# A change to a kernel

A Trainium2 kernel in raw Bass. Each change is traced through the code before it is run; then its result is given, and at the end why.

## The inputs

From the reference program:

~~~python
kernel_name = 'mk_hybrid_d1_jaxref_r8_3db85a'
~~~

The reference program's inputs, by name, type and shape:

~~~text
L0_attn_a_x: float32 [4, 1024, 128]
L0_attn_a_W_in: float32 [128, 512]
L0_attn_a_conv_w: float32 [256, 4]
L0_attn_a_conv_b: float32 [256]
L0_attn_a_W_x: float32 [256, 96]
L0_attn_a_W_dt: float32 [64, 256]
L0_attn_a_b_dt: float32 [256]
L0_attn_a_A_log: float32 [256, 16]
L0_attn_a_D: float32 [256]
L0_attn_a_W_out: float32 [256, 128]
L0_attn_b_Wq: float32 [128, 128]
L0_attn_b_bq: float32 [128]
L0_attn_b_Wk: float32 [128, 128]
L0_attn_b_bk: float32 [128]
L0_attn_b_Wv: float32 [128, 128]
L0_attn_b_bv: float32 [128]
L0_attn_b_Wo: float32 [128, 128]
L0_attn_b_bo: float32 [128]
L0_attn_b_pos_emb: float32 [1, 8, 125]
L0_ffn_weight: float32 [128, 128]
L0_ffn_aux_weight1: float32 [128, 128]
L0_ffn_aux_weight2: float32 [128, 128]
L0_ffn_bias: float32 [128]
~~~

## The kernel

This version passes the check below. Parts that the changes do not touch are left out, as marked.

~~~python
import concourse.bass as bass
from concourse import mybir
from contextlib import ExitStack
F32 = mybir.dt.float32
ALU = mybir.AluOpType
ACT = mybir.ActivationFunctionType
AX = mybir.AxisListType
def build_hybrid_block(nc, x, W_in, conv_wT, conv_b, W_x, W_dt, b_dt, A_log, D, W_out,
                       Wq, bq, Wk, bk, Wv, bv, Wo, bo, pos_emb,
                       ffn_wT, ffn_a1, ffn_a2, ffn_b, out):
    P = 128
    NB, L, DM = x.shape
    TT = L // P
    DT = W_out.shape[0] // P
    DI = DT * P
    NS = A_log.shape[1]
    TAPS = conv_wT.shape[0]
    R = W_dt.shape[0]
    XD = R + 2 * NS
    HALF = 512
    TPH = HALF // P
    NH = 16
    HD = DM // NH
    SCALE = 1.0 / HD ** 0.5
    EPS = 1e-5
    NKNOT = NB + 1
    PW = NKNOT * NH
    SP_CAP = 30.0
    xf = x.rearrange("s (j p) c -> p s j c", p=P)
    of = out.rearrange("s (j p) c -> p s j c", p=P)
    c_scratch = nc.dram_tensor("c_scratch", [NB, NS, L], F32).ap()
    ctx = ExitStack()
    with ctx:
        def sb(name, shape, scope=ctx):
            return scope.enter_context(nc.sbuf_tensor(name, shape, F32))
        def ps(name, shape):
            return ctx.enter_context(nc.psum_tensor(name, shape, F32))
        def sem(name):
            return ctx.enter_context(nc.semaphore(name))
        ident = sb("ident", [P, P])
        ones_row = sb("ones_row", [1, P])
        head_mask = sb("head_mask", [P, NH])
        neg_half = sb("neg_half", [P, TT])
        w_in = sb("w_in", [P, 2 * DI])
        conv_w_all = sb("conv_w_all", [P, TAPS, DI])
        w_tap = sb("w_tap", [P, TAPS, DI])
        conv_bias = sb("conv_bias", [P, DT])
        w_x = sb("w_x", [P, DT, XD])
        w_dt = sb("w_dt", [R, DI])
        dt_bias = sb("dt_bias", [P, DT])
        a_log = sb("a_log", [P, DT * NS])
        a_exp = sb("a_exp", [P, DT * NS])
        a_neg = sb("a_neg", [P, DT * NS])
        d_col = sb("d_col", [P, DT])
        d_diag = sb("d_diag", [P, DT, P])
        w_out = sb("w_out", [P, DT, DM])
        w_q = sb("w_q", [P, DM])
        w_k = sb("w_k", [P, DM])
        w_v = sb("w_v", [P, DM])
        bq_col = sb("bq_col", [P, 1])
# ... lines 61 to 71 left out
        f_w = sb("f_w", [P, DM])
        f_brow = sb("f_brow", [1, TPH, DM])
        xs = sb("xs", [P, NB * L])
        mamba = ExitStack()
        x_in = sb("x_in", [P, TT, P], mamba)
        x_res = sb("x_res", [P, TT, P], mamba)
        stats = sb("stats", [P, 2, TT, 6], mamba)
        mv = sb("mv", [P, 2, TT, 2], mamba)
        var_eps = sb("var_eps", [P, 2, TT], mamba)
        rstd = sb("rstd", [P, 2, TT], mamba)
        xn = sb("xn", [P, 2, TT, P], mamba)
        xnT = sb("xnT", [P, TAPS - 1 + L], mamba)
        hT = sb("hT", [P, L], mamba)
        u = sb("u", [P, DT, L], mamba)
        gate = sb("gate", [P, 2 * DT * L], mamba)
        yg = sb("yg", [P, DT, L], mamba)
        xdbl = sb("xdbl", [XD, L], mamba)
        b_tok = sb("b_tok", [P, 2 * TT * NS], mamba)
        z_exp = sb("z_exp", [P, DT, L], mamba)
        delta = sb("delta", [P, 2 * DT * L], mamba)
        duT = sb("duT", [P, 2 * TT * DI], mamba)
        ffn_t = sb("ffn_t", [P, 2, HALF], mamba)
        NDA, NC = 2, 4
        dA = sb("dA", [P, NDA, DT, L], mamba)
        duB = sb("duB", [P, 2, TPH, DI], mamba)
        h = sb("h", [P, 4, HALF], mamba)
        hC = sb("hC", [P, 4, HALF], mamba)
        c_all = sb("c_all", [P, NC, L], mamba)
        mamba.close()
        xa = sb("xa", [P, NB, P])
        c_stats = sb("c_stats", [P, 2, NB, 6])
        c_mv = sb("c_mv", [P, 2, NB, 2])
        c_ve = sb("c_ve", [P, 2, NB])
        c_rstd = sb("c_rstd", [P, 2, NB])
        xn3 = sb("xn3", [P, NB, P])
        xn4 = sb("xn4", [P, NB, P])
        xT3 = sb("xT3", [P, NB * P])
        xT4 = sb("xT4", [P, NB * P])
        qT = sb("qT", [P, NB, P])
        kT = sb("kT", [P, NB, P])
        vt = sb("vt", [P, NB * DM])
        pk = sb("pk", [P, NB, NKNOT, NH])
# ... lines 114 to 126 left out
        ob = sb("ob", [P, NB * P])
        p_y = ps("p_y", [P, DT, 2, HALF])
        p_tr = ps("p_tr", [P, 2, HALF])
        p_a = ps("p_a", [P, 2, HALF])
        s_xin, s_xres, s_out = sem("x_in_loaded"), sem("x_res_loaded"), sem("out_stored")
        s_w1, s_w2 = sem("mamba_weights"), sem("other_weights")
        s_mask = sem("masks_step")
        s_cst = sem("constants_ready")
# ... lines 135 to 144 left out
        s_u, s_gate = sem("u_ready"), sem("gate_ready")
        s_duB, s_tr, s_dA, s_scan, s_hC, s_sum = sem("duB_ready"), sem("tr_ready"), sem("dA_ready"), sem("scan_done"), sem("hC_ready"), sem("sum_done")
        s_yg = sem("y_gated")
        s_x2 = sem("x2_ready")
        s_stage3 = sem("attn_constants_step")
        c_xa, c_bn = sem("attn_x_loaded"), sem("attn_bn_stats_done")
        c_var = [sem("attn_var3"), sem("attn_var4")]
        c_vep = [sem("attn_ve3"), sem("attn_ve4")]
        c_rs = [sem("attn_rstd3"), sem("attn_rstd4")]
        c_xn = [sem("attn_xn3"), sem("attn_xn4")]
        c_bnd = [sem("attn_bn3"), sem("attn_bn4")]
        c_t1, c_t2, c_t3 = sem("x_turned"), sem("o_turned"), sem("x3_turned")
        c_e1, c_e2, c_e3 = sem("xT3_ready"), sem("oT_ready"), sem("xT4_ready")
        c_proj, c_qk, c_p, c_vp, c_prod, c_L = sem("qkv_projected"), sem("qkT_ready"), sem("p_projected"), sem("v_p_ready"), sem("qk_products"), sem("scores_ready")
        c_th, c_lgp, c_sub, c_exp, c_step = sem("gates_tanh"), sem("scores_read"), sem("logits_ready"), sem("exp_ready"), sem("attention_step")
        c_pvd, c_o, c_wo, c_x3, c_ffn, c_tanh, c_out = sem("pv_products"), sem("o_ready"), sem("wo_ready"), sem("x3_ready"), sem("ffn_ready"), sem("ffn_tanh"), sem("out_tile")
        SCAN0, TR0, HC0, SUM0, YG0 = 8, 4, 16, 4, 2
        block = ctx.enter_context(nc.Block())
        NU = 4 * NS
        A_JOBS = ["xnT0", "xnT1", "conv0", "conv1", "conv2", "conv3", "xdbl0", "xdbl1", "bt0", "bt1",
                  "z0", "z1", "z2", "z3", "gate0", "gate1", "gate2", "gate3", "duT0", "duT1", "duT2", "duT3"]
        D_JOBS = ["out0", "out1", "hT0", "hT1", "ffn0", "ffn1"]
        BOTH = ["out0", "out1", "xnT0", "xnT1", "conv0", "conv1", "conv2", "conv3", "hT0", "hT1", "ffn0", "ffn1"] + A_JOBS[6:]
        def turn_of(b):
            if isinstance(b, int):
                if b == -1:
                    return b, 0, A_JOBS, 0
                if b == 0:
                    return b, len(A_JOBS), A_JOBS, len(A_JOBS) // 2
                if b >= NB - 1:
                    before = 2 * len(A_JOBS) + (NB - 2) * len(BOTH) + (b - NB + 1) * len(D_JOBS)
                    return b, before, D_JOBS, before // 2
            return (b, b * len(BOTH) + 2 * len(A_JOBS) - len(BOTH), BOTH,
                    b * (len(BOTH) // 2) + len(A_JOBS) - len(BOTH) // 2)
        def bank_of(turn, job):
            return turn[2].index(job) % 2
        def wait_full(eng, turn, job):
            eng.wait_ge(s_full, turn[1] + turn[2].index(job) + 1)
        def empty_count(turn, job):
            k = turn[2].index(job)
            return turn[3] + k // 2 + 2
        def wait_emptied(eng, turn, job):
            eng.wait_ge(s_empty[bank_of(turn, job)], empty_count(turn, job))
        def cut(t, start, n):
            return t[:, start:start + n] if isinstance(start, int) else t[:, bass.ds(start, n)]
        def side(b, size):
            return (b % 2) * size
        def xcols(b, c):
            return cut(xs, b * L + c * HALF, HALF)
        def x_at(j):
            v = xs[:, :].rearrange("p (s j c) -> p s j c", s=NB, c=P)
            return v[:, :, j, :] if isinstance(j, int) else v[:, :, bass.ds(j, 1), :].rearrange("p s j c -> p (s j) c")
        AT = {"out0": (1, 2), "out1": (3, 4), "xnT0": (6,), "xnT1": (7,),
              "conv0": (9, 10, 11, 12), "conv1": (13, 14, 15, 16), "conv2": (17, 18, 19, 20), "conv3": (21, 22, 23, 24),
              "hT0": (25,), "hT1": (26,), "ffn0": (27, 28), "ffn1": (29, 30), "xdbl0": (31, 32), "xdbl1": (33, 34),
              "bt0": (36,), "bt1": (37,), "z0": (38,), "z1": (39,), "z2": (41,), "z3": (42,),
              "gate0": (44,), "gate1": (45,), "gate2": (47,), "gate3": (48,), "duT0": (52,), "duT1": (53,), "duT2": (55,), "duT3": (56,),
              "yg": 1, "ln1": 0, "norm1": (4, 5), "x1": (3, 5), "ln2": 8, "norm2": (12, 13), "x2": (30, 32),
              "silu": 26, "zmin": 43, "exp": 44, "delta": 47, "du": (48, 49)}
        NW1 = 12
        NW2 = 3 + TPH + 4 + 3 + NB + NH
        @block.sync
        def _(sp):
            sp.dma_start(x_in[:, :, :], xf[:, 0]).then_inc(s_xin, 16)
            sp.dma_start(w_in[:, :], W_in).then_inc(s_w1, 16)
            sp.dma_start(conv_w_all[:, :, :], conv_wT.partition_broadcast(P)).then_inc(s_w1, 16)
            sp.dma_start(w_x[:, :, :], W_x.rearrange("(t p) n -> p t n", p=P)).then_inc(s_w1, 16)
            sp.dma_start(w_dt[:, :], W_dt).then_inc(s_w1, 16)
            def load_x_in(b):
                sp.dma_start(x_in[:, :, :], xf[:, b] if isinstance(b, int) else
                             xf[:, bass.ds(b, 1)].rearrange("p s j c -> p (s j) c")).then_inc(s_xin, 16)
            def load_x_res(b):
                sp.dma_start(x_res[:, :, :], xf[:, b] if isinstance(b, int) else
                             xf[:, bass.ds(b, 1)].rearrange("p s j c -> p (s j) c")).then_inc(s_xres, 16)
            def store_c(turn):
                b = turn[0] + 1
                wait_emptied(sp, turn, "xdbl0")
                wait_emptied(sp, turn, "xdbl1")
                sp.dma_start(c_scratch[b] if isinstance(b, int) else c_scratch[bass.ds(b, 1)].rearrange("b n t -> (b n) t"),
                             xdbl[R + NS:XD, :]).then_inc(s_cst_dram, 16)
            def sp_turn(b):
                turn = turn_of(b)
                sp.wait_ge(s_cst_dram, 16 * b + 16)
                sp.nop(nofuse=True)
                for i in range(NS):
                    sp.wait_ge(s_hC, (b * NS + i - NC + 1) * 4 + HC0)
                    row = (c_scratch[b, i, :] if isinstance(b, int) else
                           c_scratch[bass.ds(b, 1), i, :].rearrange("b t -> (b t)"))
                    sp.dma_start(c_all[:, i % NC, :], row.partition_broadcast(P)).then_inc(s_cld[i % NC], 16)
                    if i == 6 and turn[2] is not D_JOBS and not (isinstance(b, int) and b + 2 >= NB):
                        sp.wait_ge(s_xn[0], 2 * b + 4)
                        load_x_in(b + 2)
                    if i == 12 and turn[2] is not D_JOBS:
                        store_c(turn)
                    if i == 14 and not (isinstance(b, int) and b == 0):
                        sp.wait_ge(s_x2, 2 * b)
                        load_x_res(b)
            load_x_res(0)
            sp.wait_ge(s_xn[0], 2)
            load_x_in(1)
            store_c(turn_of(-1))
            for b in range(NB):
                sp_turn(b)
            def load_x(j):
                sp.dma_start(xa[:, :, :], x_at(j)).then_inc(c_xa, 16)
            def store(j):
                sp.wait_ge(c_out, j + 1)
                sp.dma_start(of[:, :, j, :] if isinstance(j, int) else of[:, :, bass.ds(j, 1), :].rearrange("p s j c -> p (s j) c"),
                             ob[:, :].rearrange("p (s c) -> p s c", c=P)).then_inc(s_out, 16)
            sp.wait_ge(s_x2, 2 * NB)
            load_x(0)
            sp.wait_ge(c_xn[0], 1)
            load_x(1)
            with sp.Fori(1, TT - 1) as j:
                sp.wait_ge(c_xn[0], j + 1)
                load_x(j + 1)
                store(j - 1)
            store(TT - 2)
            store(TT - 1)
            sp.wait_ge(s_out, 16 * TT)
        @block.gpsimd
        def _(pool):
            pool.memset(ident[:, :], 0.0).then_inc(s_mask, 1)
            pool.memset(head_mask[:, :], 1.0).then_inc(s_mask, 1)
            pool.memset(ones_row[:, :], 1.0)
# ... lines 270 to 279 left out
            pool.wait_ge(s_cst, 3)
            pool.memset(hC[:, 0, 0:1], 0.0).then_inc(s_hC, HC0)
            def rstd_of(a, b):
                pool.wait_ge(s_var[a], b + 1)
                pool.nop(nofuse=True)
                pool.tensor_scalar(var_eps[:, a, :], mv[:, a, :, 1], EPS, None, ALU.add).then_inc(s_ve[a], 1)
                pool.wait_ge(s_ve[a], b + 1)
                pool.nop(nofuse=True)
                pool.tensor_tensor(rstd[:, a, :], var_eps[:, a, :], neg_half[:, :], ALU.pow).then_inc(s_rstd[a], 1)
            def times_u(b, dt):
                pool.wait_ge(s_delta, b * DT + dt + 1)
                pool.tensor_tensor(z_exp[:, dt, :], cut(delta, side(b, DT * L) + dt * L, L), u[:, dt, :], ALU.mult
                                   ).then_inc(s_du, 1)
            def add_ffn(turn, c):
                wait_emptied(pool, turn, f"ffn{c}")
                pool.tensor_tensor(xcols(turn[0] - 1, c), x_res[:, c * TPH:(c + 1) * TPH, :].rearrange("p j c -> p (j c)"),
                                   ffn_t[:, c, :], ALU.add).then_inc(s_x2, 1)
            def pool_turn(b):
                turn = turn_of(b)
                prepare, end = turn[2] is not D_JOBS, turn[2] is not A_JOBS
                for ku in range(NU):
                    i, k = ku // 4, ku % 4
                    half = k // 2
                    if k == 0:
                        pool.wait_ge(s_cld[i % NC], 16 * (b * (NS // NC) + i // NC) + 16)
                    pool.wait_ge(s_scan, b * NU + ku + 1 + SCAN0)
                    pool.wait_ge(s_sum, b * NU + ku - 3 + SUM0)
                    pool.tensor_tensor(hC[:, k, :], h[:, k, :], c_all[:, i % NC, half * HALF:(half + 1) * HALF],
                                       ALU.mult).then_inc(s_hC, 1)
# ... lines 309 to 330 left out
            def attn_rstd(a, j):
                pool.wait_ge(c_var[a], j + 1)
                pool.nop(nofuse=True)
                pool.tensor_scalar(c_ve[:, a, :], c_mv[:, a, :, 1], EPS, None, ALU.add).then_inc(c_vep[a], 1)
                pool.wait_ge(c_vep[a], j + 1)
                pool.nop(nofuse=True)
                pool.tensor_tensor(c_rstd[:, a, :], c_ve[:, a, :], neg_half[:, 0:NB], ALU.pow).then_inc(c_rs[a], 1)
            def products(j, first=False):
                pool.wait_ge(c_qk, j + 1)
                if not first:
                    pool.wait_ge(c_L, j)
                pool.tensor_tensor(qk[:, :, :, :], qT[:, :, :].unsqueeze(2).to_broadcast([P, NB, NB, P]),
                                   kT[:, :, :].unsqueeze(1).to_broadcast([P, NB, NB, P]), ALU.mult).then_inc(c_prod, 1)
            def finish(j, first=False):
                pool.wait_ge(c_tanh, j + 1)
                if not first:
                    pool.wait_ge(s_out, 16 * j)
                pool.tensor_tensor(ob[:, :], x3[:, :], ft[:, :], ALU.add).then_inc(c_out, 1)
# ... lines 349 to 366 left out
        def _(act):
            for dt in range(DT):
                act.dma_start(conv_bias[:, dt:dt + 1], conv_b[dt * P:(dt + 1) * P].rearrange("(p a) -> p a", a=1)).then_inc(s_w1, 16)
            for dt in range(DT):
                act.dma_start(dt_bias[:, dt:dt + 1], b_dt[dt * P:(dt + 1) * P].rearrange("(p a) -> p a", a=1)).then_inc(s_w1, 16)
            act.dma_start(a_log[:, :].rearrange("p (t n) -> p t n", n=NS), A_log.rearrange("(t p) n -> p t n", p=P)).then_inc(s_w1, 16)
            for dt in range(DT):
                act.dma_start(d_col[:, dt:dt + 1], D[dt * P:(dt + 1) * P].rearrange("(p a) -> p a", a=1)).then_inc(s_w1, 16)
            act.dma_start(w_out[:, :, :], W_out.rearrange("(t p) n -> p t n", p=P)).then_inc(s_w1, 16)
            act.dma_start(f_wT[:, :], ffn_wT).then_inc(s_w2, 16)
            act.dma_start(f_a1[:, :], ffn_a1).then_inc(s_w2, 16)
# ... lines 378 to 386 left out
            for hd in range(NH):
                act.dma_start(emb[hd * HD:(hd + 1) * HD, :], pos_emb[0, :, 0:NKNOT]).then_inc(s_w2, 16)
            act.wait_ge(s_w1, 16 * NW1)
            nc.scalar.activation(a_exp[:, :], a_log[:, :], ACT.Exp).then_inc(s_aexp, 1)
            def settle(b):
                if not isinstance(b, int):
                    act.nop(nofuse=True)
            def take_out(turn, job, dst, func, **kw):
                bank = bank_of(turn, job)
                wait_full(act, turn, job)
                if job[:2] in ("ga", "bt", "du"):
                    settle(turn[0])
                src = p_a[:, bank, :]
                if job[:2] == "bt":
                    src = src.rearrange("p (t n) -> p t n", n=P)[:, :, R:R + NS]
                nc.scalar.activation(dst, src, func, **kw).then_inc(s_empty[bank], 1)
            def xnT_out(turn, c):
                take_out(turn, f"xnT{c}", xnT[:, TAPS - 1 + c * HALF:TAPS - 1 + (c + 1) * HALF], ACT.Copy)
            def conv_out(turn, k):
                c, dt = k // 2, k % 2
                take_out(turn, f"conv{k}", u[:, dt, c * HALF:(c + 1) * HALF], ACT.Identity, bias=conv_bias[:, dt:dt + 1])
            def gate_out(turn, k):
                c, dt = k // 2, k % 2
                take_out(turn, f"gate{k}", cut(gate, side(turn[0] + 1, DT * L) + dt * L + c * HALF, HALF), ACT.Copy)
            def bt_out(turn, c):
                take_out(turn, f"bt{c}", cut(b_tok, side(turn[0] + 1, TT * NS) + c * TPH * NS, TPH * NS
                                             ).rearrange("p (t n) -> p t n", n=NS), ACT.Copy)
            def duT_out(turn, k):
                take_out(turn, f"duT{k}", cut(duT, side(turn[0] + 1, TT * DI) + 2 * k * DI, 2 * DI), ACT.Copy)
            def hT_out(turn, c):
                take_out(turn, f"hT{c}", hT[:, c * HALF:(c + 1) * HALF], ACT.Copy)
            def ffn_out_half(turn, c):
                take_out(turn, f"ffn{c}", ffn_t[:, c, :], ACT.Tanh)
            def silu_u(turn):
                for dt in range(DT):
                    if dt == 0:
                        for k in range(4):
                            wait_emptied(act, turn, f"conv{k}")
                    nc.scalar.activation(u[:, dt, :], u[:, dt, :], ACT.Silu).then_inc(s_u, 1)
            def silu_gate(turn):
                b = turn[0]
                before = turn_of(b - 1) if isinstance(b, int) else None
                for dt in range(DT):
                    if dt == 0:
                        if before is not None:
                            wait_emptied(act, before, "gate2")
                            wait_emptied(act, before, "gate3")
                        else:
                            act.wait_ge(s_empty[0], turn[3] - 1)
                            act.wait_ge(s_empty[1], turn[3] - 1)
                        settle(b)
                    gc = cut(gate, side(b, DT * L) + dt * L, L)
                    nc.scalar.activation(gc, gc, ACT.Silu).then_inc(s_gate, 1)
            def softplus(b):
                for dt in range(DT):
                    act.wait_ge(s_zmin, b * DT + dt + 1)
                    nc.scalar.activation(z_exp[:, dt, :], z_exp[:, dt, :], ACT.Exp).then_inc(s_zexp, 1)
                for dt in range(DT):
                    act.wait_ge(s_zexp, b * DT + dt + 1)
                    nc.scalar.activation(z_exp[:, dt, :], z_exp[:, dt, :], ACT.Ln, bias=1.0).then_inc(s_zln, 1)
            def act_turn(b):
                turn = turn_of(b)
                prepare, end = turn[2] is not D_JOBS, turn[2] is not A_JOBS
                def spread(i, half):
                    act.wait_ge(s_tr, b * NU + i * 4 + 2 * half - 2 + TR0)
                    settle(b)
                    for t in range(TPH):
                        last = nc.scalar.activation(duB[:, half, t, :], cut(duT, side(b, TT * DI) + (half * TPH + t) * DI, DI), ACT.Copy,
                                                    scale=cut(b_tok, side(b, TT * NS) + (half * TPH + t) * NS + i, 1))
                    last.then_inc(s_duB, 1)
                def pieces(since, until):
                    def due(at):
                        return since < at <= until
                    if end:
                        for c in range(2):
                            if due(AT[f"hT{c}"][-1] + 1):
                                hT_out(turn, c)
                            if due(AT[f"ffn{c}"][-1] + 1):
                                ffn_out_half(turn, c)
                    if prepare:
                        for c in range(2):
                            if due(AT[f"xnT{c}"][-1] + 1):
                                xnT_out(turn, c)
                        for k in range(4):
                            if due(AT[f"conv{k}"][-1] + 1):
                                conv_out(turn, k)
                    if due(AT["silu"]):
                        if prepare:
                            silu_u(turn)
                        silu_gate(turn)
                    if prepare:
                        for c in range(2):
                            if due(AT[f"bt{c}"][-1] + 1):
                                bt_out(turn, c)
                        if due(AT["exp"]):
                            softplus(b + 1)
                        for k in range(4):
                            if due(AT[f"gate{k}"][-1] + 1):
                                gate_out(turn, k)
                        for k in range(4):
                            if due(AT[f"duT{k}"][-1] + 1):
                                duT_out(turn, k)
                for i in range(NS):
                    spread(i, 0)
                    pieces(4 * i - 6 if i else -99, 4 * i - 5)
                    act.wait_ge(s_scan, b * NU + (i - 1) * 4 + SCAN0)
                    settle(b)
                    for dt in range(DT):
                        nc.scalar.activation(dA[:, i % NDA, dt, :], cut(delta, side(b, DT * L) + dt * L, L), ACT.Exp,
                                             scale=a_neg[:, dt * NS + i:dt * NS + i + 1]).then_inc(s_dA, 1)
                    pieces(4 * i - 5, 4 * i - 4)
                    spread(i, 1)
                    pieces(4 * i - 4, 4 * i - 2)
                pieces(4 * NS - 6, 99)
                if prepare:
                    wait_emptied(act, turn, "duT2")
                    wait_emptied(act, turn, "duT3")
                    settle(b)
            start = turn_of(-1)
# ... lines 506 to 515 left out
            for k in range(4):
                duT_out(start, k)
            wait_emptied(act, start, "duT2")
            wait_emptied(act, start, "duT3")
            act_turn(0)
            with act.Fori(1, NB - 1) as b:
# ... lines 522 to 527 left out
            def exps(j):
                act.wait_ge(c_sub, j + 1)
                nc.scalar.activation(lg[:, :, :, :], lg[:, :, :, :], ACT.Exp).then_inc(c_exp, 1)
            def turned(full, dst, done, j):
                act.wait_ge(full, j + 1)
                nc.scalar.activation(dst[:, :], p_tr[:, 1, :], ACT.Copy).then_inc(done, 1)
            def qk_out(j):
                act.wait_ge(c_proj, j + 1)
                nc.scalar.activation(qT[:, :, :].rearrange("p s t -> p (s t)"), p_y[:, 0, 0, :], ACT.Identity, bias=bq_col[:, :])
                nc.scalar.activation(kT[:, :, :].rearrange("p s t -> p (s t)"), p_y[:, 0, 1, :], ACT.Identity, bias=bk_col[:, :]
                                     ).then_inc(c_qk, 1)
            def vp_out(j):
                act.wait_ge(c_p, j + 1)
                nc.scalar.activation(vt[:, :], p_y[:, 1, 0, :], ACT.Copy)
                nc.scalar.activation(pk[:, :, :, :].rearrange("p s m h -> p (s m h)"), p_y[:, 1, 1, 0:NB * PW], ACT.Copy
                                     ).then_inc(c_vp, 1)
            def gates(j):
                act.wait_ge(c_L, j + 1)
                nc.scalar.activation(g[:, :, :, :].rearrange("p s t h -> p (s t h)"), p_tr[:, 0, 0:NB * NB * NH], ACT.Tanh,
                                     scale=0.5 * SCALE).then_inc(c_th, 1)
            def ffn_out(j, first=False):
                act.wait_ge(c_ffn, j + 1)
                if not first:
                    act.wait_ge(c_out, j)
                nc.scalar.activation(ft[:, :], p_a[:, 1, :], ACT.Tanh).then_inc(c_tanh, 1)
# ... lines 553 to 564 left out
                    gates(j + 1)
            turned(c_t1, xT3, c_e1, 0)
            qk_out(0)
            vp_out(0)
            gates(0)
            act_step(0, first=True)
            act_step(1, second=True)
            with act.Fori(2, TT - 1) as j:
                act_step(j)
            act_step(TT - 1, last=True)
            turned(c_t3, xT4, c_e3, TT - 1)
            ffn_out(TT - 1)
        @block.vector
        def _(dve):
            dve.wait_ge(s_w1, 16 * NW1)
            nc.vector.tensor_tensor(w_tap[:, :, :], conv_w_all[:, :, :],
                                    w_in[:, 0:DI].unsqueeze(1).to_broadcast([P, TAPS, DI]), ALU.mult)
            dve.wait_ge(s_aexp, 1)
            nc.vector.tensor_scalar(a_neg[:, :], a_exp[:, :], -1.0, None, ALU.mult)
            dve.wait_ge(s_cst, 3)
            for dt in range(DT):
                nc.vector.tensor_scalar(d_diag[:, dt, :], ident[:, :], d_col[:, dt:dt + 1], None, ALU.mult)
            nc.vector.memset(stats[:, 0, 0:1], 0.0).then_inc(s_prep, 1)
            dve.wait_ge(s_prep, 1)
            nc.vector.memset(stats[:, 0, 0:1], 0.0).then_inc(s_scan, SCAN0)
            dve.wait_ge(s_pprep, 1)
            nc.vector.tensor_copy(f_pT[:, :], p_tr[:, 0, 0:DM]).then_inc(s_prep, 1)
            dve.wait_ge(s_pprep, 2)
            nc.vector.tensor_copy(f_w[:, :], p_tr[:, 1, 0:DM]).then_inc(s_prep, 1)
            dve.wait_ge(s_w2, 16 * NW2)
            nc.vector.tensor_copy(emb_step[:, 0:1], emb[:, 0:1])
# ... lines 596 to 602 left out
            def ln_stats(a, xb, b, part):
                for j in range(part * TPH, (part + 1) * TPH):
                    last = nc.vector.bn_stats(stats[:, a, j, :], xb[:, j, :])
                if part:
# ... lines 607 to 612 left out
            def ln_norm(a, xb, b, c):
                if c == 0:
                    dve.wait_ge(s_rstd[a], b + 1)
                for j in range(c * TPH, (c + 1) * TPH):
                    last = nc.vector.tensor_scalar(xn[:, a, j, :], xb[:, j, :], mv[:, a, j, 0:1], rstd[:, a, j:j + 1],
                                                   ALU.subtract, ALU.mult)
                last.then_inc(s_xn[a], 1)
            def ln1_stats(b, part):
                if part == 0:
                    dve.wait_ge(s_xin, 16 * b + 16)
                    dve.nop(nofuse=True)
                ln_stats(0, x_in, b, part)
            def ln2_stats(turn, part):
                if part == 0:
                    for c in range(2):
                        wait_emptied(dve, turn, f"out{c}")
                    dve.nop(nofuse=True)
                ln_stats(1, x_res, turn[0] - 1, part)
            def xdbl_out(turn, c):
                bank = bank_of(turn, f"xdbl{c}")
                wait_full(dve, turn, f"xdbl{c}")
                nc.vector.tensor_copy(xdbl[:, c * HALF:(c + 1) * HALF], p_a[0:XD, bank, :]).then_inc(s_empty[bank], 1)
            def z_out(turn, k):
                c, dt = k // 2, k % 2
                bank = bank_of(turn, f"z{k}")
                wait_full(dve, turn, f"z{k}")
                nc.vector.tensor_scalar(cut(delta, side(turn[0] + 1, DT * L) + dt * L + c * HALF, HALF), p_a[:, bank, :],
                                        dt_bias[:, dt:dt + 1], None, ALU.add).then_inc(s_empty[bank], 1)
            def z_min(turn):
                for k in range(2, 4):
                    wait_emptied(dve, turn, f"z{k}")
                for dt in range(DT):
                    nc.vector.tensor_scalar(z_exp[:, dt, :], cut(delta, side(turn[0] + 1, DT * L) + dt * L, L), SP_CAP, None,
                                            ALU.min).then_inc(s_zmin, 1)
            def z_max(b, dt):
                dve.wait_ge(s_zln, b * DT + dt + 1)
                d = cut(delta, side(b, DT * L) + dt * L, L)
                nc.vector.tensor_tensor(d, d, z_exp[:, dt, :], ALU.max).then_inc(s_delta, 1)
            def gate_y(b):
                dve.wait_ge(s_sum, b * NU + NU + SUM0)
                dve.wait_ge(s_gate, b * DT + DT)
                for dt in range(DT):
                    nc.vector.tensor_tensor(yg[:, dt, :], p_y[:, dt, :, :].rearrange("p a t -> p (a t)"),
                                            cut(gate, side(b, DT * L) + dt * L, L), ALU.mult).then_inc(s_yg, 1)
            def add_out(turn, c):
                b = turn[0] - 1
                bank = bank_of(turn, f"out{c}")
                if c == 0:
                    dve.wait_ge(s_xres, 16 * b + 16)
                wait_full(dve, turn, f"out{c}")
                xh = x_res[:, c * TPH:(c + 1) * TPH, :].rearrange("p j c -> p (j c)")
                nc.vector.tensor_tensor(xh, p_a[:, bank, :], xh, ALU.add).then_inc(s_empty[bank], 1)
            def dve_turn(b):
                turn = turn_of(b)
                prepare, end = turn[2] is not D_JOBS, turn[2] is not A_JOBS
                for ku in range(NU):
                    i, k = ku // 4, ku % 4
                    half, dt = k // 2, k % 2
                    if half == 0:
                        dve.wait_ge(s_dA, (b * NS + i) * DT + dt + 1)
                    dve.wait_ge(s_tr, b * NU + ku + 1 + TR0)
                    dve.wait_ge(s_hC, b * NU + ku - 3 + HC0)
                    dve.wait_ge(s_scan, b * NU + ku - 1 + SCAN0)
                    nc.vector.tensor_tensor_scan(h[:, k, :], dA[:, i % NDA, dt, half * HALF:(half + 1) * HALF],
                                                 p_tr[:, k % 2, :],
                                                 0.0 if half == 0 else h[:, dt, HALF - 1:HALF],
                                                 ALU.mult, ALU.add).then_inc(s_scan, 1)
                    if end:
                        if ku == AT["yg"]:
                            gate_y(b - 1)
                        for c in range(2):
                            if ku == AT["x1"][c]:
                                add_out(turn, c)
                            if ku == AT["ln2"] + c:
                                ln2_stats(turn, c)
                            if ku == AT["norm2"][c]:
                                ln_norm(1, x_res, b - 1, c)
                    if prepare:
                        for c in range(2):
                            if ku == AT["ln1"] + c:
                                ln1_stats(b + 1, c)
                            if ku == AT["norm1"][c]:
                                ln_norm(0, x_in, b + 1, c)
                            if ku == AT[f"xdbl{c}"][-1] + 1:
                                xdbl_out(turn, c)
                        for j in range(4):
                            if ku == AT[f"z{j}"][-1] + 1:
                                z_out(turn, j)
                        if ku == AT["zmin"]:
                            z_min(turn)
                        for dt in range(DT):
                            if ku == AT["delta"] + dt:
                                z_max(b + 1, dt)
            start = turn_of(-1)
            for c in range(2):
                ln1_stats(0, c)
            for c in range(2):
                ln_norm(0, x_in, 0, c)
            for c in range(2):
                xdbl_out(start, c)
            for k in range(4):
                z_out(start, k)
# ... lines 715 to 728 left out
            NSTEP = 13
            def attn_stats(a, xb, j):
                for t in range(NB):
                    last = nc.vector.bn_stats(c_stats[:, a, t, :], xb[:, t * P:(t + 1) * P])
                last.then_inc(c_bnd[a], 1)
                dve.wait_ge(c_bnd[a], j + 1)
                dve.nop(nofuse=True)
                for t in range(NB):
                    last = nc.vector.bn_aggr(c_mv[:, a, t, :], c_stats[:, a, t, :])
                last.then_inc(c_var[a], 1)
            def attn_norm(a, xb, xnb, j):
                dve.wait_ge(c_rs[a], j + 1)
                for t in range(NB):
                    last = nc.vector.tensor_scalar(xnb[:, t, :], xb[:, t * P:(t + 1) * P], c_mv[:, a, t, 0:1],
                                                   c_rstd[:, a, t:t + 1], ALU.subtract, ALU.mult)
                last.then_inc(c_xn[a], 1)
            xaf = xa[:, :, :].rearrange("p s c -> p (s c)")
            def stats3(j):
                dve.wait_ge(c_xa, 16 * j + 16)
                dve.nop(nofuse=True)
                attn_stats(0, xaf, j)
            def residual(j, first=False):
                dve.wait_ge(c_wo, j + 1)
                if not first:
                    dve.wait_ge(c_out, j)
                nc.vector.tensor_tensor(x3[:, :].rearrange("p (s c) -> p s c", c=P), p_a[:, 0, :].rearrange("p (s c) -> p s c", c=P),
                                        x_at(j), ALU.add).then_inc(c_x3, 1)
                dve.wait_ge(c_x3, j + 1)
                dve.nop(nofuse=True)
                attn_stats(1, x3, j)
            def logits(j):
                k = [0]
                def link(ins):
                    k[0] += 1
                    ins.then_inc(c_step, 1)
                    dve.wait_ge(c_step, j * NSTEP + k[0])
# ... lines 765 to 794 left out
                def link(ins):
                    k[0] += 1
                    ins.then_inc(c_step, 1)
                    dve.wait_ge(c_step, j * NSTEP + k[0])
# ... lines 799 to 808 left out
            def mix(j):
                dve.wait_ge(c_pvd, j + 1)
                nc.vector.tensor_reduce(o_tok[:, :, :], pv[:, :, :, :].rearrange("p s t c -> p s c t"), AX.X, ALU.add).then_inc(c_o, 1)
# ... lines 812 to 833 left out
        def _(pe):
            pe.wait_ge(s_w2, 16 * NW2)
            nc.tensor.matmul(p_tr[:, 0, 0:DM], f_a1[:, :], f_wT[:, :], start=True, stop=True).then_inc(s_pprep, 1)
            pe.wait_ge(s_prep, 2)
            nc.tensor.matmul(p_tr[:, 1, 0:DM], f_pT[:, :], f_a2[:, :], start=True, stop=True).then_inc(s_pprep, 1)
            nc.tensor.matmul(p_a[0:1, 0, 0:DM], bv_col[:, :], w_o[:, :], start=True, stop=True).then_inc(s_pprep, 1)
            pe.wait_ge(s_prep, 3)
            pe.wait_ge(s_stage3, 3)
            nc.tensor.matmul(p_tr[:, 0, 0:2], ident[:, :], ident[:, 0:2], start=True, stop=True).then_inc(s_tr, TR0)
            pe.sem_inc(s_sum, SUM0)
            pe.sem_inc(s_yg, YG0)
            for bank in range(2):
                pe.sem_inc(s_empty[bank], 1)
            def start_job(turn, job):
                k = turn[2].index(job)
                pe.wait_ge(s_empty[k % 2], turn[3] + k // 2 + 1)
                return p_a[:, k % 2, :]
            def bank(turn, job):
                return p_a[:, bank_of(turn, job), :]
            def transposes(turn, job, src, cols=P):
                o = start_job(turn, job)
                for t, a in enumerate(src):
                    last = nc.tensor.transpose(o[:, t * P:t * P + cols], a, ident[0:cols, 0:cols])
                last.then_inc(s_full, 1)
            def do_xnT(turn, c):
                pe.wait_ge(s_xn[0], 2 * (turn[0] + 1) + c + 1)
                transposes(turn, f"xnT{c}", [xn[:, 0, c * TPH + t, :] for t in range(TPH)])
            def do_conv(turn, k, tap):
                c, dt = k // 2, k % 2
                if tap == 0:
                    wait_emptied(pe, turn, f"xnT{c}")
                    start_job(turn, f"conv{k}")
                mm = nc.tensor.matmul(bank(turn, f"conv{k}"), w_tap[:, tap, dt * P:(dt + 1) * P],
# ... lines 867 to 869 left out
            def do_gate(turn, k):
                c, dt = k // 2, k % 2
                nc.tensor.matmul(start_job(turn, f"gate{k}"), w_in[:, DI + dt * P:DI + (dt + 1) * P],
                                 xnT[:, TAPS - 1 + c * HALF:TAPS - 1 + (c + 1) * HALF],
                                 start=True, stop=True).then_inc(s_full, 1)
            def do_xdbl(turn, c, dt):
                if dt == 0:
                    start_job(turn, f"xdbl{c}")
                pe.wait_ge(s_u, (turn[0] + 1) * DT + dt + 1)
                mm = nc.tensor.matmul(bank(turn, f"xdbl{c}")[0:XD, :], w_x[:, dt, :], u[:, dt, c * HALF:(c + 1) * HALF],
                                      start=(dt == 0), stop=(dt == DT - 1))
                if dt == DT - 1:
                    mm.then_inc(s_full, 1)
            def do_bt(turn, c):
                wait_emptied(pe, turn, f"xdbl{c}")
                transposes(turn, f"bt{c}", [xdbl[:, (c * TPH + t) * P:(c * TPH + t + 1) * P] for t in range(TPH)], XD)
            def do_z(turn, k):
                c, dt = k // 2, k % 2
                nc.tensor.matmul(start_job(turn, f"z{k}"), w_dt[:, dt * P:(dt + 1) * P], xdbl[0:R, c * HALF:(c + 1) * HALF],
                                 start=True, stop=True).then_inc(s_full, 1)
            def do_duT(turn, k):
                pe.wait_ge(s_du, (turn[0] + 1) * DT + DT)
                transposes(turn, f"duT{k}", [z_exp[:, dt, (2 * k + t) * P:(2 * k + t + 1) * P] for t in range(2) for dt in range(DT)])
            def do_out(turn, c, part):
                if part == 0:
                    pe.wait_ge(s_yg, (turn[0] - 1) * DT + DT + YG0)
                    start_job(turn, f"out{c}")
                o = bank(turn, f"out{c}")
                for t in range(2 * part, 2 * part + 2):
                    for dt in range(DT):
                        last = nc.tensor.matmul(o[:, t * P:(t + 1) * P], yg[:, dt, (c * TPH + t) * P:(c * TPH + t + 1) * P],
                                                w_out[:, dt, :], start=(dt == 0), stop=(dt == DT - 1))
                if part:
                    last.then_inc(s_full, 1)
            def do_hT(turn, c):
                pe.wait_ge(s_xn[1], 2 * (turn[0] - 1) + c + 1)
                transposes(turn, f"hT{c}", [xn[:, 1, c * TPH + t, :] for t in range(TPH)])
            def do_ffn(turn, c, part):
                if part == 0:
                    wait_emptied(pe, turn, f"hT{c}")
                    nc.tensor.matmul(start_job(turn, f"ffn{c}"), ones_row[:, :], f_brow[:, :, :].rearrange("a t n -> a (t n)"),
                                     start=True, stop=False, skip_group_check=True)
                    return
                o = bank(turn, f"ffn{c}")
                for t in range(TPH):
                    last = nc.tensor.matmul(o[:, t * P:(t + 1) * P], hT[:, (c * TPH + t) * P:(c * TPH + t + 1) * P],
                                            f_w[:, :], start=False, stop=True, skip_group_check=True)
                last.then_inc(s_full, 1)
            def pe_turn(b):
                turn = turn_of(b)
                prepare, end = turn[2] is not D_JOBS, turn[2] is not A_JOBS
                def turn_back(ku):
                    k = ku % 4
                    half, dt = k // 2, k % 2
                    pe.wait_ge(s_duB, (b * NS + ku // 4) * 2 + half + 1)
                    pe.wait_ge(s_scan, b * NU + ku - 1 + SCAN0)
                    for t in range(TPH):
                        last = nc.tensor.transpose(p_tr[:, k % 2, t * P:(t + 1) * P], duB[:, half, t, dt * P:(dt + 1) * P], ident[:, :])
                    last.then_inc(s_tr, 1)
                LAG = 3
                for ku in range(LAG):
                    turn_back(ku)
                for dt in range(DT):
                    pe.wait_ge(s_yg, (b - 1) * DT + dt + 1 + YG0)
                    for c in range(2):
                        nc.tensor.matmul(p_y[:, dt, c, :], d_diag[:, dt, :], u[:, dt, c * HALF:(c + 1) * HALF],
                                         start=True, stop=False, skip_group_check=True)
                for ku in range(NU):
                    k = ku % 4
                    if ku + LAG < NU:
                        turn_back(ku + LAG)
                    pe.wait_ge(s_hC, b * NU + ku + 1 + HC0)
                    nc.tensor.matmul(p_y[:, k % 2, k // 2, :], ident[:, :], hC[:, k, :], start=False, stop=(ku >= NU - 4),
                                     skip_group_check=True).then_inc(s_sum, 1)
                    if end:
# ... lines 945 to 947 left out
                    if prepare:
                        for c in range(2):
                            if ku in AT[f"xnT{c}"]:
                                do_xnT(turn, c)
                        for j in range(4):
                            if ku in AT[f"conv{j}"]:
                                do_conv(turn, j, AT[f"conv{j}"].index(ku))
                    if end:
                        for c in range(2):
                            if ku in AT[f"hT{c}"]:
                                do_hT(turn, c)
                            if ku in AT[f"ffn{c}"]:
                                do_ffn(turn, c, AT[f"ffn{c}"].index(ku))
                    if prepare:
                        for c in range(2):
                            if ku in AT[f"xdbl{c}"]:
                                do_xdbl(turn, c, AT[f"xdbl{c}"].index(ku))
                            if ku in AT[f"bt{c}"]:
                                do_bt(turn, c)
# ... lines 967 to 1003 left out
            def turn4(src, need, full, j, freed):
                pe.wait_ge(need, j + 1)
                if freed is not None:
                    pe.wait_ge(*freed)
                for t in range(NB):
                    last = nc.tensor.transpose(p_tr[:, 1, t * P:(t + 1) * P], src[:, t, :], ident[:, :])
                last.then_inc(full, 1)
            def project(j, first=False):
# ... lines 1012 to 1014 left out
                nc.tensor.matmul(p_y[:, 0, 0, :], w_q[:, :], xT3[:, :], start=True, stop=True)
                nc.tensor.matmul(p_y[:, 0, 1, :], w_k[:, :], xT3[:, :], start=True, stop=True).then_inc(c_proj, 1)
                for t in range(NB):
                    nc.tensor.matmul(p_y[:, 1, 0, t * DM:(t + 1) * DM], xT3[:, t * P:(t + 1) * P], w_v[:, :], start=True, stop=True)
# ... lines 1019 to 1032 left out
            def rows(bank, bias, lhs, w, done):
                nc.tensor.matmul(p_a[:, bank, :], ones_row[:, :], bias[:, :, :].rearrange("a t n -> a (t n)"), start=True, stop=False,
                                 skip_group_check=True)
                for t in range(NB):
                    last = nc.tensor.matmul(p_a[:, bank, t * P:(t + 1) * P], lhs[:, t * P:(t + 1) * P], w[:, :],
                                            start=False, stop=True, skip_group_check=True)
                last.then_inc(done, 1)
            def out_project(j, first=False):
                pe.wait_ge(c_e2, j + 1)
                if not first:
                    pe.wait_ge(c_x3, j)
                rows(0, bo_row, oT, w_o, c_wo)
            def ffn(j, first=False):
                pe.wait_ge(c_e3, j + 1)
                if not first:
                    pe.wait_ge(c_tanh, j)
                rows(1, f_brow, xT4, f_w, c_ffn)
# ... lines 1050 to 1062 left out
            for c in range(2):
                wait_emptied(pe, turn_of(NB), f"ffn{c}")
            turn4(xn3, c_xn[0], c_t1, 0, None)
            project(0, first=True)
# ... lines 1067 to 1074 left out
_INS = [("L0_attn_a_x", 0), ("L0_attn_a_W_in", 0), ("L0_attn_a_conv_w", 1), ("L0_attn_a_conv_b", 0), ("L0_attn_a_W_x", 0),
# ... lines 1076 to 1079 left out
_OUT = (4, 1024, 128)
def kernel(**inputs):
# ... lines 1082 to 1087 left out
    for name, turned in _INS:
# ... lines 1089 to 1091 left out
        args.append(nc.dram_tensor(key, a.shape, _mybir.dt.from_np(a.dtype), kind="ExternalInput").ap())
    args.append(nc.dram_tensor("out_0_dram", _OUT, _mybir.dt.float32, kind="ExternalOutput").ap())
# ... lines 1094 to 1097 left out
~~~

## The check

Each version is built for the chip and then run in the instruction-level simulator with its race detector on. The run must end, and the outputs must be finite and agree with the reference within bounds. A version can fail by a data race, a semaphore race, a deadlock, NaN or inf, wrong values, a read of memory that it has not written, or a refusal by the build. The simulator fills memory that was never written with NaN and refuses most reads of bytes that still belong to an earlier tile.

## Change 1, to the kernel above

~~~diff
--- before.py
+++ after.py
@@ -42,7 +42,6 @@
         head_mask = sb("head_mask", [P, NH])
         neg_half = sb("neg_half", [P, TT])
         w_in = sb("w_in", [P, 2 * DI])
-        conv_w_all = sb("conv_w_all", [P, TAPS, DI])
         w_tap = sb("w_tap", [P, TAPS, DI])
         conv_bias = sb("conv_bias", [P, DT])
         w_x = sb("w_x", [P, DT, XD])
@@ -93,8 +92,9 @@
         ffn_t = sb("ffn_t", [P, 2, HALF], mamba)
         NDA, NC = 2, 4
         dA = sb("dA", [P, NDA, DT, L], mamba)
-        duB = sb("duB", [P, 2, TPH, DI], mamba)
+        duB = sb("duB", [P, 4, TPH, DI], mamba)
         h = sb("h", [P, 4, HALF], mamba)
+        conv_w_all = h[:, 0:TAPS * DI // HALF, :].rearrange("p a n -> p (a n)").rearrange("p (k n) -> p k n", n=DI)
         hC = sb("hC", [P, 4, HALF], mamba)
         c_all = sb("c_all", [P, NC, L], mamba)
         mamba.close()
@@ -158,7 +158,7 @@
         c_proj, c_qk, c_p, c_vp, c_prod, c_L = sem("qkv_projected"), sem("qkT_ready"), sem("p_projected"), sem("v_p_ready"), sem("qk_products"), sem("scores_ready")
         c_th, c_lgp, c_sub, c_exp, c_step = sem("gates_tanh"), sem("scores_read"), sem("logits_ready"), sem("exp_ready"), sem("attention_step")
         c_pvd, c_o, c_wo, c_x3, c_ffn, c_tanh, c_out = sem("pv_products"), sem("o_ready"), sem("wo_ready"), sem("x3_ready"), sem("ffn_ready"), sem("ffn_tanh"), sem("out_tile")
-        SCAN0, TR0, HC0, SUM0, YG0 = 8, 4, 16, 4, 2
+        SCAN0, TR0, HC0, SUM0, YG0 = 8, 8, 16, 4, 2
         block = ctx.enter_context(nc.Block())
         NU = 4 * NS
         A_JOBS = ["xnT0", "xnT1", "conv0", "conv1", "conv2", "conv3", "xdbl0", "xdbl1", "bt0", "bt1",
@@ -196,18 +196,20 @@
             return v[:, :, j, :] if isinstance(j, int) else v[:, :, bass.ds(j, 1), :].rearrange("p s j c -> p (s j) c")
         AT = {"out0": (1, 2), "out1": (3, 4), "xnT0": (6,), "xnT1": (7,),
               "conv0": (9, 10, 11, 12), "conv1": (13, 14, 15, 16), "conv2": (17, 18, 19, 20), "conv3": (21, 22, 23, 24),
-              "hT0": (25,), "hT1": (26,), "ffn0": (27, 28), "ffn1": (29, 30), "xdbl0": (31, 32), "xdbl1": (33, 34),
-              "bt0": (36,), "bt1": (37,), "z0": (38,), "z1": (39,), "z2": (41,), "z3": (42,),
-              "gate0": (44,), "gate1": (45,), "gate2": (47,), "gate3": (48,), "duT0": (52,), "duT1": (53,), "duT2": (55,), "duT3": (56,),
-              "yg": 1, "ln1": 0, "norm1": (4, 5), "x1": (3, 5), "ln2": 8, "norm2": (12, 13), "x2": (30, 32),
-              "silu": 26, "zmin": 43, "exp": 44, "delta": 47, "du": (48, 49)}
+              "hT0": (25,), "hT1": (26,), "ffn0": (27, 28), "ffn1": (29, 30), "xdbl0": (33, 34), "xdbl1": (35, 36),
+              "bt0": (38,), "bt1": (39,), "z0": (40,), "z1": (41,), "z2": (43,), "z3": (44,),
+              "gate0": (46,), "gate1": (47,), "gate2": (49,), "gate3": (50,), "duT0": (54,), "duT1": (55,), "duT2": (57,), "duT3": (58,),
+              "yg": 1, "ln1": 0, "norm1": (4, 5), "x1": (5, 7), "ln2": 9, "norm2": (14, 15), "x2": (34, 36),
+              "silu": 28, "zmin": 45, "exp": 46, "delta": 50, "du": (51, 52)}
+        ACT_AFTER = 3
+        DVE_AFTER = 3
         NW1 = 12
         NW2 = 3 + TPH + 4 + 3 + NB + NH
         @block.sync
         def _(sp):
             sp.dma_start(x_in[:, :, :], xf[:, 0]).then_inc(s_xin, 16)
             sp.dma_start(w_in[:, :], W_in).then_inc(s_w1, 16)
-            sp.dma_start(conv_w_all[:, :, :], conv_wT.partition_broadcast(P)).then_inc(s_w1, 16)
+            sp.dma_start(conv_w_all, conv_wT.partition_broadcast(P)).then_inc(s_w1, 16)
             sp.dma_start(w_x[:, :, :], W_x.rearrange("(t p) n -> p t n", p=P)).then_inc(s_w1, 16)
             sp.dma_start(w_dt[:, :], W_dt).then_inc(s_w1, 16)
             def load_x_in(b):
@@ -448,10 +450,10 @@
                 turn = turn_of(b)
                 prepare, end = turn[2] is not D_JOBS, turn[2] is not A_JOBS
                 def spread(i, half):
-                    act.wait_ge(s_tr, b * NU + i * 4 + 2 * half - 2 + TR0)
+                    act.wait_ge(s_tr, b * NU + i * 4 + 2 * half - 6 + TR0)
                     settle(b)
                     for t in range(TPH):
-                        last = nc.scalar.activation(duB[:, half, t, :], cut(duT, side(b, TT * DI) + (half * TPH + t) * DI, DI), ACT.Copy,
+                        last = nc.scalar.activation(duB[:, 2 * (i % 2) + half, t, :], cut(duT, side(b, TT * DI) + (half * TPH + t) * DI, DI), ACT.Copy,
                                                     scale=cut(b_tok, side(b, TT * NS) + (half * TPH + t) * NS + i, 1))
                     last.then_inc(s_duB, 1)
                 def pieces(since, until):
@@ -459,16 +461,16 @@
                         return since < at <= until
                     if end:
                         for c in range(2):
-                            if due(AT[f"hT{c}"][-1] + 1):
+                            if due(AT[f"hT{c}"][-1] + ACT_AFTER):
                                 hT_out(turn, c)
-                            if due(AT[f"ffn{c}"][-1] + 1):
+                            if due(AT[f"ffn{c}"][-1] + ACT_AFTER):
                                 ffn_out_half(turn, c)
                     if prepare:
                         for c in range(2):
-                            if due(AT[f"xnT{c}"][-1] + 1):
+                            if due(AT[f"xnT{c}"][-1] + ACT_AFTER):
                                 xnT_out(turn, c)
                         for k in range(4):
-                            if due(AT[f"conv{k}"][-1] + 1):
+                            if due(AT[f"conv{k}"][-1] + ACT_AFTER):
                                 conv_out(turn, k)
                     if due(AT["silu"]):
                         if prepare:
@@ -476,15 +478,15 @@
                         silu_gate(turn)
                     if prepare:
                         for c in range(2):
-                            if due(AT[f"bt{c}"][-1] + 1):
+                            if due(AT[f"bt{c}"][-1] + ACT_AFTER):
                                 bt_out(turn, c)
                         if due(AT["exp"]):
                             softplus(b + 1)
                         for k in range(4):
-                            if due(AT[f"gate{k}"][-1] + 1):
+                            if due(AT[f"gate{k}"][-1] + ACT_AFTER):
                                 gate_out(turn, k)
                         for k in range(4):
-                            if due(AT[f"duT{k}"][-1] + 1):
+                            if due(AT[f"duT{k}"][-1] + ACT_AFTER):
                                 duT_out(turn, k)
                 for i in range(NS):
                     spread(i, 0)
@@ -577,7 +579,7 @@
         @block.vector
         def _(dve):
             dve.wait_ge(s_w1, 16 * NW1)
-            nc.vector.tensor_tensor(w_tap[:, :, :], conv_w_all[:, :, :],
+            nc.vector.tensor_tensor(w_tap[:, :, :], conv_w_all,
                                     w_in[:, 0:DI].unsqueeze(1).to_broadcast([P, TAPS, DI]), ALU.mult)
             dve.wait_ge(s_aexp, 1)
             nc.vector.tensor_scalar(a_neg[:, :], a_exp[:, :], -1.0, None, ALU.mult)
@@ -693,10 +695,10 @@
                                 ln1_stats(b + 1, c)
                             if ku == AT["norm1"][c]:
                                 ln_norm(0, x_in, b + 1, c)
-                            if ku == AT[f"xdbl{c}"][-1] + 1:
+                            if ku == AT[f"xdbl{c}"][-1] + DVE_AFTER:
                                 xdbl_out(turn, c)
                         for j in range(4):
-                            if ku == AT[f"z{j}"][-1] + 1:
+                            if ku == AT[f"z{j}"][-1] + DVE_AFTER:
                                 z_out(turn, j)
                         if ku == AT["zmin"]:
                             z_min(turn)
@@ -924,7 +926,7 @@
                     pe.wait_ge(s_duB, (b * NS + ku // 4) * 2 + half + 1)
                     pe.wait_ge(s_scan, b * NU + ku - 1 + SCAN0)
                     for t in range(TPH):
-                        last = nc.tensor.transpose(p_tr[:, k % 2, t * P:(t + 1) * P], duB[:, half, t, dt * P:(dt + 1) * P], ident[:, :])
+                        last = nc.tensor.transpose(p_tr[:, k % 2, t * P:(t + 1) * P], duB[:, 2 * (ku // 4 % 2) + half, t, dt * P:(dt + 1) * P], ident[:, :])
                     last.then_inc(s_tr, 1)
                 LAG = 3
                 for ku in range(LAG):
~~~

### Trace

1. Hunks in order.
 - `conv_w_all` loses its own tensor of 4 × 256 × 4 = 4096 bytes.
 - `duB` goes from 2 to 4 slots, and `conv_w_all` becomes a view of `h[:, 0:2, :]`.
 - `TR0` goes from 4 to 8 (semaphore `s_tr`).
 - `AT` moves the positions of x1, ln2, norm2, x2, xdbl, bt, z, gate, duT, silu, zmin, exp, delta and du. New constants `ACT_AFTER = 3` and `DVE_AFTER = 3`.
 - The DMA and the `w_tap` product use the view.
 - `spread` waits on `- 6 + TR0` and writes slot `2 * (i % 2) + half`.
 - `pieces` uses `ACT_AFTER` for hT, ffn, xnT, conv, bt, gate and duT.
 - `dve_turn` uses `DVE_AFTER` for `xdbl_out` and `z_out`.
 - `turn_back` reads slot `2 * (ku // 4 % 2) + half`.

 Constants, from the output shape, the job tables and the positions in `AT`: NB=4, L=1024, DM=128, DT=2, DI=256, TAPS=4. NS=16 and NU=64 are taken from the positions running up to 58 and the `i == 14` branches.

2. Does the view have the right shape and a writer before its reader? `h[:, 0:TAPS * DI // HALF, :]` is `h[:, 0:2, :]`, 1024 floats per partition, reshaped to [128, 4, 256]. `sp.dma_start(conv_w_all, ...)` raises `s_w1`, and the vector queue does `dve.wait_ge(s_w1, 16 * NW1)` before the product.
 The later overwrite is the first scan, on the same engine. Between them stand `memset(...).then_inc(s_prep, 1)`, `dve.wait_ge(s_prep, 1)` and the `s_scan` start value. Pool reads `h` only after scans. The Trainium skill calls the Vector queue strict FIFO, and that semaphore wait sits between the read and the overwrite. This closes.

3. Space: growth is 8192 − 4096 = 4096 bytes. The mamba scope now sums as follows: x_in and x_res 8192, stats to rstd 640, xn 8192, xnT 4108, hT 4096, u 8192, gate 16384, yg 8192, xdbl 4096, b_tok 1024, z_exp 8192, delta 16384, duT 16384, ffn_t 4096, dA 16384, duB 16384, h 8192, hC 8192, c_all 16384. That is 173708 bytes.
 The printed tensors outside the scope come to 31996 (R=64, XD=96), giving 205704. Against about 208 KiB (by the Trainium skill's SBUF page) about 7,100 bytes remain for lines 61 to 71, which are left out. The used names from there (w_o, bo_row, f_wT, f_a1, f_a2, f_pT, bk_col, bv_col, emb and others) come to about 5 KB. No overflow is shown.

4. Are the four `duB` slots released correctly? On turn 0 `spread(0,0)`, `(0,1)`, `(1,0)`, `(1,1)` wait for 2, 4, 6, 8, all met by the matmul that raises `s_tr` by `TR0` = 8. `spread(2,0)` rewrites slot 0 and waits for 8 − 6 + 8 = 10, which is turn-backs 0 and 1, the readers of slot 0. `spread(15,1)` waits for 60 + 2 − 6 + 8 = 64: turn-backs up to 55, which are the readers for i=13, half 1. In turn 1, `spread(0,0)` waits for 64 − 6 + 8, turn-backs up to 57, the readers for i=14 half 0. NS is even, so the parity carries over. The PE side waits for `(b * NS + ku // 4) * 2 + half + 1`, as before. The slots hold.

5. The dA buffers: does the looser `s_tr` wait expose them? Their reuse has its own `act.wait_ge(s_scan, b * NU + (i - 1) * 4 + SCAN0)`, which covers the scans of i−2. Closed by that line.

6. The x1, ln2 and norm2 moves: `add_out` runs at vector steps 5 and 7, after PE steps 2 and 4. `ln2_stats` starts at 9, after both `add_out` calls, so its `wait_emptied` on out0 and out1 is met by its own earlier instructions. xnT1 at PE step 7 needs out1 emptied at vector step 7. That scan needs turn-back 7, issued at PE step 4, so there is no cycle. Pool's placement of `rstd_of` and `du` is left out.

7. The Scalar drains: a piece due at d reads a job finished by PE at d − 3. conv3 is due at 27, and `silu` at 28 waits for conv3 after it; that order holds. Does `softplus` at 46 wait for vector work? It waits on `s_zmin`, produced by `z_min`, so the vector order must be followed.

8. The vector steps for z. `AT` gives z0 40, z1 41, z2 43, z3 44, and the call is at `ku == AT[f"z{j}"][-1] + DVE_AFTER`: steps 43, 44, 46 and 47. `z_min` is at `AT["zmin"]` = 45. Its first lines are `for k in range(2, 4): wait_emptied(dve, turn, f"z{k}")`. Who raises that count? Only `z_out`, on the same vector queue, at steps 46 and 47, behind the wait.

 Before the change z3 was at 42 + 1 = 43 and zmin at 43, with the `z_out` loop ahead of the `zmin` test in the same step, so the wait came after its producers.

9. Can the count be met by anything else? Turn 0 has `turn_of(0)` = (0, 22, A_JOBS, 11). z2 has index 12: bank 0, `empty_count` = 11 + 6 + 2 = 19.
 `s_empty[0]` gets 1 at the start from `pe.sem_inc`, 11 from the start turn, and in turn 0 one each for indices 0, 2, 4, 6, 8, 10 (xnT0, conv0, conv2, xdbl0, bt0, z0): 18. z0 has been drained at step 43. The 19th increment is z2's own.
 The next job in bank 0 after z2 is gate0, index 14, whose `start_job` waits for 11 + 7 + 1 = 19, so PE cannot supply it either.

10. Is step 45 reached, and is the branch live? In turn 0 `prepare` is true because the job list is `A_JOBS`. The opening sequence calls `z_out` directly; its remaining lines are left out, but turn 0 does not depend on them for this order. Scans up to 45 depend on turn-backs, dA and hC, none of which needs z2 drained. The vector queue therefore stops inside `z_min` with `s_empty[0]` at 18 against 19.

11. What follows: scan 46 never issues, so Pool stops at unit 46, Scalar stops at `s_zmin` in `softplus`, and PE stops at gate0 or at `s_hC`. Nothing on another engine raises `s_empty[0]`. The remaining moves (`delta` 50, gate, duT) are never reached.

12. Weighing: the aliasing of `h` and the four-slot `duB` close on their own waits, and the space sum shows no overflow in the printed parts. The `zmin` position ahead of two drains of the same queue is a self-wait, certain on every schedule in the first steady turn. The forecast is a hang, with the vector queue waiting for an increment that only its own later instruction makes.

Verdict before the run: it deadlocks (chance of passing: 3 in 100).

### Result

The version deadlocked.

~~~text
DeadlockException: Deadlock detected!
simulate(): machine quiescent with 29 timeline(s) still parked — deadlock:
  core 0 I-101: parked on SemWait { wait: SyncWait { sync_type: semaphore, id: 139, ant_name: Some("hC_ready"), wait_mode: sem_ge_imm, wait_value: Some(64), wait_reg: None }, receive_overhead_ns: 0 }
  core 0 I-1546: parked on SemWait { wait: SyncWait { sync_type: semaphore, id: 128, ant_name: Some("z_capped"), wait_mode: sem_ge_imm, wait_value: Some(3), wait_reg: None }, receive_overhead_ns: 8 }
  core 0 I-3577: parked on SemWait { wait: SyncWait { sync_type: semaphore, id: 121, ant_name: Some("pa_empty0"), wait_mode: sem_ge_imm, wait_value: Some(19), wait_reg: None }, receive_overhead_ns: 11 }
[cut]
~~~

## Trying a fix

Steps 8 and 9 found it: `pa_empty0` at 19 is `z_min`'s wait for z2. The `z_capped` wait for 3 is likely `softplus(1)`, and `hC_ready` at 64 is sync's at i=15; the rest is cut. `"zmin"` must not precede z3's drain, step 47.

~~~diff
--- before.py
+++ after.py
@@ -201,5 +201,5 @@
               "gate0": (46,), "gate1": (47,), "gate2": (49,), "gate3": (50,), "duT0": (54,), "duT1": (55,), "duT2": (57,), "duT3": (58,),
               "yg": 1, "ln1": 0, "norm1": (4, 5), "x1": (5, 7), "ln2": 9, "norm2": (14, 15), "x2": (34, 36),
-              "silu": 28, "zmin": 45, "exp": 46, "delta": 50, "du": (51, 52)}
+              "silu": 28, "zmin": 47, "exp": 46, "delta": 50, "du": (51, 52)}
         ACT_AFTER = 3
         DVE_AFTER = 3
~~~

At step 47 the `z_out` loop runs ahead of the `zmin` test, so z2 and z3 are drained before `z_min` waits. Scalar enters `softplus` at 46 only after `dA` and both spreads for i=12, so scans 47 to 50 do not wait for it, and `delta` stays later. No space changes. The remaining risk is a hidden hang or race in Pool's left-out placements; the printed drains show no further cycle. Chance of passing: 86 in 100.

The patched version passed the check.

The run confirms that `"zmin": 47` closes the hang and that no further hang, race or overflow shows in the check; it was not run on a chip. The patch cures the fault, and the whole of the change otherwise stands. It gives up slack: `z_min` to `"delta": 50` shrinks from the five steps of change 1 to three. Scalar may reach `softplus` ahead of the cap, and then it waits there on `s_zmin`. That wait closes no cycle. Pool's left-out placements were named as a risk, not guessed at.

## Why change 1 failed

The deciding rule is from the code: a queue cannot pass its own unmet wait, so a drain must stand ahead of any wait for it on the same queue. Before the change, the last drain and the cap shared step 43, with the `z_out` loop ahead of the `zmin` test. The patch restores that tie at step 47. A chip would hang too, since the Trainium skill calls the VectorE queue strict FIFO.

The trace in hindsight. The forecast of a deadlock was right, and steps 8 and 9 decided it.

Step 11 is false in "PE stops at gate0 or at `s_hC`". After scan 45 `s_scan` is 8 + 46 = 54, and PE at unit 45 first calls `turn_back(48)`, which waits for 47 + 8 = 55, before either place. PE's gate0 would wait for the same 19, but PE never reaches it, so the reported `pa_empty0` wait is `z_min`'s. Its "Nothing on another engine raises `s_empty[0]`" is also too wide: Scalar's `take_out` does, but its next drain in bank 0 is gate0, which waits behind z2.

Step 3's remainder rested on left-out lines; that the failing version reached the simulator settles the space. The patched version keeps the `h` alias and the four `duB` slots, so those doubts are settled in simulation.

To carry over. When a hand-written schedule adds a delay to drain steps, compare every wait on those drains with the new steps on the same queue: here `"zmin"` must not come before the last `z_out`, 44 + 3 = 47.
